# A change to a kernel

A Trainium2 kernel in Tile for eight cores. Each change is traced through the code before it is run; then its result is given, and at the end why.

## The inputs

From the reference program:

~~~python
kernel_name = 'mk_audio_tower_d1_tok_audfeat512_r4_853c15'
~~~

The reference program's inputs, by name, type and shape, before any split over the cores:

~~~text
x: bfloat16 [8, 64, 1000]
L0_tok_W1: bfloat16 [202, 808]
L0_tok_b1: bfloat16 [808]
L0_tok_W2: bfloat16 [808, 128]
L0_tok_b2: bfloat16 [128]
L0_attn_A: bfloat16 [32, 32]
L0_attn_B: bfloat16 [32, 128]
L0_attn_C: bfloat16 [128, 32]
L0_attn_D: bfloat16 [128]
L0_attn_log_dt: bfloat16 [128]
L0_attn_W_out: bfloat16 [128, 128]
L0_attn_b_out: bfloat16 [128]
L0_ffn_Wuz: bfloat16 [256, 128]
L0_ffn_buz: bfloat16 [256]
L0_ffn_Wwz: bfloat16 [256, 256]
L0_ffn_bwz: bfloat16 [256]
L0_ffn_Wur: bfloat16 [256, 128]
L0_ffn_bur: bfloat16 [256]
L0_ffn_Wwr: bfloat16 [256, 256]
L0_ffn_bwr: bfloat16 [256]
L0_ffn_Wu: bfloat16 [256, 128]
L0_ffn_bu: bfloat16 [256]
L0_ffn_Ww: bfloat16 [256, 256]
L0_ffn_bw: bfloat16 [256]
L0_ffn_Wo: bfloat16 [128, 256]
L0_ffn_bo: bfloat16 [128]
~~~

## The kernel

This version passes the check below. Lines that stand in the diff are not repeated here, as marked.

~~~python
import numpy as np
import ml_dtypes
import concourse.bass as bass
import concourse.tile as tile
from concourse import mybir
DT = mybir.dt
AF = mybir.ActivationFunctionType
OP = mybir.AluOpType
ET = mybir.EngineType
F32, F16, BF = DT.float32, DT.float16, DT.bfloat16
L = 320
CHUNKS = [(0, 16), (16, 32), (32, 64), (64, 128), (128, 192), (192, 256), (256, 320)]
NDBL = 19
PI = float(np.pi)
def input_shard_spec():
    return {"x": (("core_a", "core_b", "hbm"), None, None)}
def _dft_table():
    n = np.arange(200)[:, None].astype(np.float64)
    k = np.arange(101)[None, :].astype(np.float64)
    ph = 2 * np.pi * ((n * k) % 200) / 200
    c, s = np.cos(ph), -np.sin(ph)
    s[:, 0] = 0.0
    s[:, 100] = 0.0
    out = np.zeros((128, 2, 2, 2, 101), ml_dtypes.bfloat16)
    for i, m in enumerate((c, s)):
        hi = m.astype(ml_dtypes.bfloat16)
        lo = (m - hi.astype(np.float64)).astype(ml_dtypes.bfloat16)
        for j, w in enumerate((hi, lo)):
            out[:, 0, j, i] = w[:128]
            out[:72, 1, j, i] = w[128:]
    ident = np.eye(128, dtype=ml_dtypes.bfloat16)
    return np.concatenate([ident, out.reshape(128, -1)], axis=1)
def kernel(tc, ins, outs):
    nc = tc.nc
    from contextlib import ExitStack
    with ExitStack() as es:
        sb = es.enter_context(tc.sbuf_pool(name="sb", bufs=1))
        def T(shape, dt, name):
            return sb.tile(shape, dt, name=name)
        mm = nc.tensor.matmul
        V, A_, G = nc.vector, nc.scalar, nc.gpsimd
        table = nc.inline_tensor(_dft_table(), name="dfttab")
        tab = T([128, 128 + 808], BF, "tab")
        x_sb = T([128, 3, 256], BF, "x_sb")
        xr = ins["x"][:, :, :].flatten().rearrange("(t p) -> t p", p=200)
        ld = T([128, 128], BF, "ld")
        a_bf = T([32, 32], BF, "a_bf")
        b_bf = T([32, 128], BF, "b_bf")
        c_bf = T([128, 32], BF, "c_bf")
        d_bf = T([128, 1], BF, "d_bf")
        w1a = T([102, 808], BF, "w1a")
        w1b = T([101, 808], BF, "w1b")
        w2 = T([101, 8, 128], BF, "w2")
        b2bc = T([128, 128], BF, "b2bc")
        bobc = T([128, 128], BF, "bobc")
        wout = T([128, 128], BF, "wout")
        wn = {k: T([128, 2, 256], BF, "wn" + k) for k in "rzc"}
        un = {k: T([128, 2, 128], BF, "un" + k) for k in "rzc"}
        won = T([128, 256], BF, "won")
        biasL = T([128, 3, 256], BF, "biasL")
        boP = T([128, 128], BF, "boP")
        ab16, an16 = T([102, L], F16, "ab16"), T([101, L], F16, "an16")
        ones = T([128, 128], BF, "ones")
        nhalf = T([128, 1], F32, "nhalf")
        tiny = T([128, 1], F32, "tiny")
        G.memset(nhalf[:], -0.5)
        G.memset(tiny[:], 1e-30)
        G.memset(x_sb[:, :, 200:256], 0.0)
        G.memset(x_sb[64:128, 2, 0:200], 0.0)
        G.memset(ab16[96:102, :], 1.0 / 32)
        G.memset(boP[:], 0.0)
        G.memset(biasL[:], 0.0)
        G.memset(ones[:], 1.0)
# ... lines 74 to 82 stand in the diff
        sp.dma_start(out=w1a[0:101, :], in_=ins["L0_tok_W1"][0:101, :])
        sp.dma_start(out=w1a[101:102, :], in_=ins["L0_tok_b1"][:].unsqueeze(0))
        sp.dma_start(out=w2[:], in_=ins["L0_tok_W2"][:, :].rearrange("(c p) d -> p c d", p=101))
        sp.dma_start(out=b2bc[:], in_=ins["L0_tok_b2"][:].partition_broadcast(128))
        sp.dma_start(out=b_bf[:], in_=ins["L0_attn_B"][:, :])
        sp.dma_start(out=wout[:], in_=ins["L0_attn_W_out"][:, :])
        sp.dma_start(out=c_bf[:], in_=ins["L0_attn_C"][:, :])
        sp.dma_start(out=d_bf[:], in_=ins["L0_attn_D"][:].unsqueeze(1))
        sp.dma_start(out=bobc[:], in_=ins["L0_attn_b_out"][:].partition_broadcast(128))
        for k in "rzc":
            sp.dma_start(out=wn[k][:], in_=ins["L0_ffn_Ww" + suf[k]][:, :].rearrange("(h p) d -> p h d", p=128))
            sp.dma_start(out=un[k][:], in_=ins["L0_ffn_Wu" + suf[k]][:, :].rearrange("(h p) d -> p h d", p=128))
        for i, k in enumerate("rzc"):
            sp.dma_start(out=biasL[0:1, i, :], in_=ins["L0_ffn_bu" + suf[k]][:].unsqueeze(0))
            sp.dma_start(out=biasL[1:2, i, :], in_=ins["L0_ffn_bw" + suf[k]][:].unsqueeze(0))
        sp.dma_start(out=won[:], in_=ins["L0_ffn_Wo"][:, :])
        sp.dma_start(out=boP[0:1, :], in_=ins["L0_ffn_bo"][:].unsqueeze(0))
        idb = tab[:, 0:128]
        dft = tab[:, 128:].rearrange("p (k j i f) -> p k j i f", k=2, j=2, i=2)
        id16 = T([128, 128], F16, "id16")
        id32 = T([32, 32], F32, "id32")
        I2 = T([32, 32], F32, "I2")
        pk = es.enter_context(tc.psum_pool(name="pk", bufs=1))
        U = pk.tile([128, 512], F32, name="U")
        X = pk.tile([128, 512], F32, name="X")
        pro = ExitStack()
# ... lines 109 to 117 stand in the diff
        Rm = [T([32, 32], F32, f"Rm{i}") for i in range(3)]
        Pm = [T([32, 32], F32, f"Pm{i}") for i in range(2)]
        AbT, BbT = T([128, 128], F16, "AbT"), T([128, 128], F16, "BbT")
        b32 = T([32, 128], F32, "b32")
        qR, qP = pR[:32, 0:32], pP[:32, 0:32]
# ... lines 123 to 175 stand in the diff
        h = T([128, 3, 128], F32, "h")
        hb2 = T([128, 3, 128], F32, "hb2")
        x1 = T([128, 3, 128], F16, "x1")
        x1T = T([128, 384], F16, "x1T")
        nj = (128, 128, 64)
        def layernorm(dst, src, nm, eng=None):
            n = src.shape[0]
            p0 = src.base_partition() if callable(src.base_partition) else src.base_partition
            st = T([128, 6], F32, "st" + nm)
            ag = T([128, 2], F32, "ag" + nm)
            rs = T([128, 1], F32, "rs" + nm)
            ve = T([128, 1], F32, "ve" + nm)
            sl = slice(p0, p0 + n)
            ops = [
                lambda: V.bn_stats(st[sl, :], src),
                lambda: V.bn_aggr(ag[sl, :], st[sl, :]),
                lambda: V.tensor_scalar(ve[sl, :], ag[sl, 1:2], 1e-5, None, op0=OP.add),
                lambda: G.tensor_tensor(rs[sl, :], ve[sl, :], nhalf[sl, :], op=OP.pow),
                lambda: (eng or V).tensor_scalar(dst, src, ag[sl, 0:1], rs[sl, 0:1], op0=OP.subtract, op1=OP.mult),
            ]
            return ops
        slices = ((0, 128, (0,)), (128, L, (1, 2)))
        f = {}
# ... lines 199 to 313 stand in the diff
        hist = T([128, L + 1, 4], F32, "hist")
        V.memset(hist[:, 0, :], 0.0)
        hv = lambda t: hist[:, t, :].rearrange("p (m i) -> p m i", i=2)[:, :, 1]
        hs16 = T([128, 2, 384], F16, "hs16")
        G.memset(hs16[:], 0.0)
        WS = T([128, 2, 256], F16, "WS")
        two = lambda n, dt: [T([128, 2], dt, n + str(i)) for i in range(2)]
        z, rh = two("z", F32), two("rh", F16)
        four = lambda n: [T([128, 2, 2], F32, n + str(i)) for i in range(2)]
        om, cv = four("om"), four("cv")
        for t in om:
            G.memset(t[:], 0.0)
        flat = lambda x: x[:].rearrange("p m i -> p (m i)")
        c16 = two("c16", F16)
        vp = [T([128, 2, 2], F16, f"vp{i}") for i in range(2)]
        h1 = T([128, 3, 128], F32, "h1")
        x2 = [T([128, 128], F16, f"x2_{i}") for i in range(2)]
        for t in x2:
            G.memset(t[:], 0.0)
        x2T = [T([128, 64], F16, f"x2T_{i}") for i in range(2)]
        o32 = T([128, 128], F32, "o32")
        mine = T([128, 3, 128], BF, "mine")
        G.memset(mine[:], 0.0)
        started = set()
        def wmm(bank, col, w, kh, m, rhs):
            mm(bank[m][:, col:col + 1], w[:, kh, m * 128:(m + 1) * 128], rhs, start=False, stop=True, skip_group_check=True)
        def ssm_mm(k):
            if 0 < k < L:
                mm(U[:, k:k + 1], AbT[:], S[:, k - 1:k], start=False, stop=True, skip_group_check=True)
        def ssm_act(k):
            if k < L:
                A_.activation(S[:, k:k + 1], U[:, k:k + 1], AF.Tanh)
        def bulk(ci, which):
            t0, t1 = CHUNKS[ci]
            for i, k in enumerate("rzc"):
                if k not in which:
                    continue
                for m in range(2):
                    bk = PB[k][m]
                    st = (k, m) not in started
                    started.add((k, m))
                    mm(bk[:, t0:t1], UW[:, i, m * 128:(m + 1) * 128], x2T[ci % 2][:, 0:t1 - t0], start=st, stop=False, skip_group_check=True)
                    mm(bk[:, t0:t1], biasL[:, i, m * 128:(m + 1) * 128], ones[:, 0:t1 - t0], start=False, stop=True, skip_group_check=True)
        def post(ci):
            t0, t1 = CHUNKS[ci]
            j = t0 // 128
            p1 = t1 - j * 128
            p0 = 0 if t1 <= 32 else t0 - j * 128
            sl = slice(p0, p1)
            hh = h1[sl, j, :]
            xx = x2[ci % 2]
            ln = layernorm(xx[sl, :], hh, f"b{ci}", G)
            off = t0 - j * 128
            def a_mm():
                mm(X[:, 0:128], S[:, j * 128:(j + 1) * 128], WCT[:], start=True, stop=True)
            def a_add():
                V.tensor_tensor(hh, X[sl, 0:128], hb2[sl, j, :], op=OP.add)
            def tr():
                mm(X[:, 0:t1 - t0], xx[:], id16[:, off:off + t1 - t0], start=True, stop=True)
            def cp():
                A_.activation(x2T[ci % 2][:, 0:t1 - t0], X[:, 0:t1 - t0], AF.Copy)
            return [
                [("pe", a_mm), ("dve", a_add)],
                [("dve", ln[0])],
                [("dve", ln[1])],
                [("dve", ln[2])],
                [("pool", ln[3]), ("pool", ln[4])],
                [("pe", tr)],
                [("act", cp), ("pe", lambda: bulk(ci, "r"))],
                [("pe0", lambda: bulk(ci, "c")), ("pe", lambda: bulk(ci, "z"))],
            ]
        def outp(t0, t1):
            j = t0 // 128
            sl = slice(t0 - j * 128, t1 - j * 128)
            def cv():
                A_.activation(hs16[:, :, t0:t1], hist[:, t0 + 1:t1 + 1, :].rearrange("p t (m i) -> p m t i", i=2)[:, :, :, 1], AF.Copy)
            def om_():
                for kh in range(2):
                    mm(X[:, 0:128], hs16[:, kh, j * 128:(j + 1) * 128], WoT[:, kh, :], start=(kh == 0), stop=False)
                mm(X[:, 0:128], ones[:], boP[:], start=False, stop=True)
            def sg():
                A_.activation(o32[sl, :], X[sl, 0:128], AF.Sigmoid)
            def ad():
                G.tensor_tensor(mine[sl, j, :], o32[sl, :], h1[sl, j, :], op=OP.add)
            return [[("act", cv)], [("pe", om_)], [("act", sg)], [("pool", ad)]]
        sched = {}
        def place(start, items):
            for i, it in enumerate(items):
                for slot, f in it:
                    sched.setdefault((start + i, slot), []).append(f)
        def run(t, slot):
            for f in sched.get((t, slot), []):
# ... lines 406 to 415 stand in the diff
            CC = ps.tile([128, 2, 512], F32, name="CC")
            ZZ = ps.tile([128, 2, 512], F32, name="ZZ")
            PB = {k: (b[:, 0, :], b[:, 1, :]) for k, b in (("r", RR), ("c", CC), ("z", ZZ))}
            for it in post(0):
                for s in ("act", "pe", "pe0", "dve", "dve0", "pool"):
                    for slot, f in it:
                        if slot == s:
                            f()
            cur = nssm
            ci = 1
            tnow = 0
# ... lines 427 to 432 stand in the diff
                a, b = t % 2, 1 - t % 2
                RP = slice(408 + 2 * a, 410 + 2 * a)
                if t > 0:
                    for kh in range(2):
                        for m in range(2):
                            wmm(PB["r"], t, WS, kh, m, c16[b][:, kh:kh + 1])
                    ssm_act(cur)
                    cur += 1
                    for kh in range(2):
                        V.tensor_tensor(vp[b][:, kh, 1:2], om[b][:, kh, 1:2], c16[b][:, kh:kh + 1], op=OP.mult)
                    V.tensor_tensor_scan(hist[:, t, :], flat(om[b]), flat(cv[b]), 0.0, op0=OP.mult, op1=OP.add)
                    for kh, m in ((0, 1), (1, 0), (1, 1)):
                        wmm(PB["z"], t, W["z"], kh, m, vp[b][:, kh, 0:1])
                    ssm_mm(cur)
                    for kh in range(2):
                        for m in range(2):
                            wmm(PB["z"], t, W["z"], kh, m, vp[b][:, kh, 1:2])
                    A_.activation(RR[:, 0, RP], RR[:, :, t], AF.Sigmoid)
                    ssm_act(cur)
                    cur += 1
                    run(t, "dve0")
                    V.tensor_tensor(rh[a][:], RR[:, 0, RP], hv(t), op=OP.mult)
                A_.activation(om[a][:, 0, 1:2], ZZ[:, 0, t:t + 1], AF.Sigmoid, scale=-1.0)
                A_.activation(z[a][:], ZZ[:, :, t], AF.Sigmoid)
                A_.activation(om[a][:, 1, 1:2], ZZ[:, 1, t:t + 1], AF.Sigmoid, scale=-1.0)
                G.tensor_tensor(vp[a][:, :, 0], z[a][:], hv(t), op=OP.mult)
                G.tensor_tensor(cv[a][:, :, 1], z[a][:], hv(t), op=OP.mult)
                run(t, "pool")
                run(t, "pe0")
                ssm_mm(cur)
                if t > 0:
                    for m in range(2):
                        for kh in range(2):
                            wmm(PB["c"], t, W["c"], kh, m, rh[a][:, kh:kh + 1])
                if t < L - 1:
                    A_.activation(WS[:, 0, 192:256], W["r"][:, 0, 192:256], AF.Copy, scale=om[a][:, 0, 1:2])
                run(t, "act")
                for m in range(2):
                    A_.activation(c16[a][:, m:m + 1], PB["c"][m][:, t:t + 1], AF.Tanh)
                A_.activation(cv[a][:, :, 0], CC[:, :, t], AF.Tanh)
                run(t, "pe")
                if t < L - 1:
                    run(t, "dve")
                    V.tensor_scalar(WS[:, 0, 0:192], W["r"][:, 0, 0:192], om[a][:, 0, 1:2], None, op0=OP.mult)
                    V.tensor_scalar(WS[:, 1, :], W["r"][:, 1, :], om[a][:, 1, 1:2], None, op0=OP.mult)
                    for kh in range(2):
                        for m in range(2):
                            wmm(PB["r"], t + 1, W["r"], kh, m, vp[a][:, kh, 0:1])
                    wmm(PB["z"], t + 1, W["z"], 0, 0, vp[a][:, 0, 0:1])
                else:
                    run(t, "dve")
            a = (L - 1) % 2
            V.tensor_tensor_scan(hist[:, L, :], flat(om[a]), flat(cv[a]), 0.0, op0=OP.mult, op1=OP.add)
            for t in range(L, L + 8):
                for s in ("pe0", "act", "pe", "dve", "dve0", "pool"):
                    run(t, s)
            for it in outp(256, 320):
                for slot, f in it:
                    f()
        every = T([128, 8, 384], BF, "every")
        with tc.collective(replica_groups=[list(range(8))], shared_outs=[every[:]], sems=1) as cc:
            (recv,) = cc.sems
            cc.remote_dma_broadcast_einops(every[:], mine[:].rearrange("p a b -> p (a b)"), remote_sem=recv, repeat="R p f -> S p R f")
            cc.wait_inc(recv, 16, acquire=[every[:]])
        out = outs[0]
        ev = every[:].rearrange("p r (j d) -> p r j d", j=3)
        for j in range(2):
            (nc.sync if j else nc.scalar).dma_start(out=out[:, j * 128:(j + 1) * 128, :].rearrange("r p d -> p r d"), in_=ev[:, :, j, :])
        nc.sync.dma_start(out=out[:, 256:320, :].rearrange("r p d -> p r d"), in_=ev[:64, :, 2, :])
~~~

## The check

Each version is built for the chip and then run in the instruction-level simulator with its race detector on. The run must end, and the outputs must be finite and agree with the reference within bounds. A version can fail by a data race, a semaphore race, a deadlock, NaN or inf, wrong values, a read of memory that it has not written, or a refusal by the build. The simulator fills memory that was never written with NaN and refuses most reads of bytes that still belong to an earlier tile. Tile gives a tile its slot at its first write; tiles of one tag take their slots in the order in which the code first writes them, while other ready work may be reordered; a deadlock over slots is found when the kernel is built.

## Change 1, to the kernel above

~~~diff
--- before.py
+++ after.py
@@ -74,9 +74,10 @@
         suf = {"r": "r", "z": "z", "c": ""}
         sp, ac = nc.sync, nc.scalar
         sp.dma_start(out=ld[:], in_=ins["L0_attn_log_dt"][:].partition_broadcast(128))
-        ac.dma_start(out=tab[:], in_=table[:, :])
+        ac.dma_start(out=tab[:, 0:128], in_=table[:, 0:128])
         sp.dma_start(out=x_sb[:, 0, 0:200], in_=xr[0:128, :])
         sp.dma_start(out=a_bf[:], in_=ins["L0_attn_A"][:, :])
+        sp.dma_start(out=tab[:, 128:], in_=table[:, 128:])
         sp.dma_start(out=x_sb[:, 1, 0:200], in_=xr[128:256, :])
         sp.dma_start(out=x_sb[:64, 2, 0:200], in_=xr[256:320, :])
         sp.dma_start(out=w1b[:], in_=ins["L0_tok_W1"][101:202, :])
@@ -109,9 +110,8 @@
         pp = pro.enter_context(tc.psum_pool(name="pp", bufs=1))
         pR, pP, pRE, pIM, pH0, pH1 = [pp.tile([128, 512], F32, name="q" + n) for n in ("R", "P", "RE", "IM", "H0", "H1")]
         plan = []
-        def at(t, *fns):
-            for fn in fns:
-                plan.append((t, len(plan), fn))
+        def op(eng, dur, fn, r, w, pr, rel=0.0):
+            plan.append((eng, dur, fn, tuple(r.split()), tuple(w.split()), pr, rel))
         e, dts, mh = T([128, 128], F32, "e"), T([128, 1], F32, "dts"), T([128, 2], F32, "mh")
         M, Msq, Mq, MqT, Xm, XT, Zm, invT = [T([32, 32], F32, n) for n in ("M", "Msq", "Mq", "MqT", "Xm", "XT", "Zm", "invT")]
         ss, Dr = T([32, 1], F32, "ss"), T([32, 1], F32, "Dr")
@@ -123,53 +123,60 @@
         AX = mybir.AxisListType.X
         G.memset(AbT[:], 0.0)
         G.memset(BbT[:], 0.0)
-        at(11.1, lambda: A_.activation(e[:], ld[:], AF.Exp),
-           lambda: V.tensor_copy(id32[:], tab[:32, 0:32]),
-           lambda: V.tensor_scalar(e[:], e[:], 1e-4, 1.0, op0=OP.max, op1=OP.min),
-           lambda: V.reduce_sum(dts[:], e[:], axis=AX),
-           lambda: V.tensor_scalar(mh[:, 0:1], dts[:], -0.5 / 128, None, op0=OP.mult),
-           lambda: V.scalar_tensor_tensor(M[:], a_bf[:], mh[:32, 0:1], id32[:], op0=OP.mult, op1=OP.add),
-           lambda: V.tensor_tensor(Msq[:], M[:], M[:], op=OP.mult),
-           lambda: V.reduce_sum(ss[:], Msq[:], axis=AX),
-           lambda: G.tensor_tensor(Dr[:], ss[:], nhalf[:32, :], op=OP.pow))
-        at(13.5, lambda: V.tensor_scalar(mh[:, 1:2], dts[:], 1.0 / 128, None, op0=OP.mult),
-           lambda: V.tensor_scalar(I2[:], id32[:], 2.0, None, op0=OP.mult))
-        at(14.1, lambda: V.tensor_scalar(Mq[:], M[:], Dr[:, 0:1], None, op0=OP.mult),
-           lambda: V.transpose(MqT[:], Mq[:]))
-        TA = 14.7
-        at(TA, lambda: mm(qR, MqT[:], MqT[:], start=True, stop=True),
-           lambda: V.scalar_tensor_tensor(Rm[0][:], qR, -1.0 / 32, id32[:], op0=OP.mult, op1=OP.add),
-           lambda: V.tensor_tensor(Pm[0][:], Rm[0][:], id32[:], op=OP.add))
-        DA = 0.604
+        def vop(dur, fn, r, w, pr=0, rel=0.0):
+            op("DVE", dur, fn, r, w, pr, rel)
+        def pop(dur, fn, r, w, pr=0, rel=0.0):
+            op("PE", dur, fn, r, w, pr, rel)
+        def aop(dur, fn, r, w, pr=0, rel=0.0):
+            op("ACT", dur, fn, r, w, pr, rel)
+        def gop(dur, fn, r, w, pr=0, rel=0.0):
+            op("POOL", dur, fn, r, w, pr, rel)
+        scr = T([128, 2], F32, "scr")
+        gop(0.23, lambda: G.tensor_copy(id16[:], idb), "", "id16", 3, 12.0)
+        gop(0.23, lambda: G.tensor_copy(b32[:], b_bf[:]), "", "b32", 3, 16.0)
+        aop(0.2, lambda: A_.activation(e[:], ld[:], AF.Exp), "", "e tbl", 0, 11.0)
+        vop(0.085, lambda: V.tensor_copy(id32[:], tab[:32, 0:32]), "", "id32", 0, 11.4)
+        vop(0.135, lambda: V.tensor_scalar(e[:], e[:], 1e-4, 1.0, op0=OP.max, op1=OP.min), "e", "e")
+        vop(0.2, lambda: V.reduce_sum(dts[:], e[:], axis=AX), "e", "dts")
+        vop(0.07, lambda: V.tensor_scalar(mh[:, 0:1], dts[:], -0.5 / 128, None, op0=OP.mult), "dts", "mh0")
+        vop(0.163, lambda: V.scalar_tensor_tensor(M[:], a_bf[:], mh[:32, 0:1], id32[:], op0=OP.mult, op1=OP.add), "mh0 id32", "M")
+        vop(0.1, lambda: V.tensor_tensor(Msq[:], M[:], M[:], op=OP.mult), "M", "Msq")
+        vop(0.1, lambda: V.reduce_sum(ss[:], Msq[:], axis=AX), "Msq", "ss")
+        gop(0.505, lambda: G.tensor_tensor(Dr[:], ss[:], nhalf[:32, :], op=OP.pow), "ss", "Dr")
+        vop(0.07, lambda: V.tensor_scalar(mh[:, 1:2], dts[:], 1.0 / 128, None, op0=OP.mult), "dts", "mh1", 3)
+        vop(0.085, lambda: V.tensor_scalar(I2[:], id32[:], 2.0, None, op0=OP.mult), "id32", "I2", 3)
+        vop(0.146, lambda: V.tensor_scalar(Mq[:], M[:], Dr[:, 0:1], None, op0=OP.mult), "M Dr", "Mq")
+        vop(0.1, lambda: V.transpose(MqT[:], Mq[:]), "Mq", "MqT")
+        pop(0.107, lambda: mm(qR, MqT[:], MqT[:], start=True, stop=True), "MqT", "qR")
+        vop(0.1, lambda: V.scalar_tensor_tensor(Rm[0][:], qR, -1.0 / 32, id32[:], op0=OP.mult, op1=OP.add), "qR id32", "R0")
+        vop(0.1, lambda: V.tensor_tensor(Pm[0][:], Rm[0][:], id32[:], op=OP.add), "R0 id32", "P0")
+        def upd(k):
+            b = (k + 1) % 3
+            pop(0.107, lambda: mm(qP, Rm[b][:], Pm[k % 2][:], start=True, stop=True), f"R{b} P{k % 2}", "qP")
+            vop(0.102, lambda: V.tensor_tensor(Pm[1 - k % 2][:], qP, Pm[k % 2][:], op=OP.add), f"qP P{k % 2}", f"P{1 - k % 2}")
         def dbl(k):
             a, b = k % 3, (k + 1) % 3
-            t = TA + DA * (k + 1)
-            at(t, lambda: mm(qR, Rm[a][:], Rm[a][:], start=True, stop=True))
+            pop(0.107, lambda: mm(qR, Rm[a][:], Rm[a][:], start=True, stop=True), f"R{a}", "qR")
             if k > 0:
-                upd(k - 1, t + 0.01)
-            at(t + 0.29, lambda: V.tensor_copy(Rm[b][:], qR))
-        def upd(k, t):
-            b = (k + 1) % 3
-            at(t, lambda: mm(qP, Rm[b][:], Pm[k % 2][:], start=True, stop=True))
-            at(t + 0.3, lambda: V.tensor_tensor(Pm[1 - k % 2][:], qP, Pm[k % 2][:], op=OP.add))
+                upd(k - 1)
+            vop(0.098, lambda: V.tensor_copy(Rm[b][:], qR), "qR", f"R{b}")
         for k in range(NDBL):
             dbl(k)
-        TE = TA + DA * (NDBL + 1)
-        upd(NDBL - 1, TE)
+        upd(NDBL - 1)
         P = Pm[NDBL % 2]
+        pn = f"P{NDBL % 2}"
         pB = pR[:, 64:96]
-        at(TE + 0.6, lambda: mm(qR, Mq[:], P[:], start=True, stop=True),
-           lambda: mm(qP, P[:], Mq[:], start=True, stop=True),
-           lambda: V.tensor_scalar(Xm[:], qR, 1.0 / 32, None, op0=OP.mult),
-           lambda: V.tensor_scalar(XT[:], qP, 1.0 / 32, None, op0=OP.mult))
-        at(TE + 1.2, lambda: mm(qR, MqT[:], Xm[:], start=True, stop=True),
-           lambda: V.tensor_tensor(Zm[:], I2[:], qR, op=OP.subtract))
-        at(TE + 1.8, lambda: mm(qP, Zm[:], XT[:], start=True, stop=True),
-           lambda: V.tensor_scalar(invT[:], qP, Dr[:, 0:1], None, op0=OP.mult))
-        at(TE + 2.4, lambda: mm(pB, b32[:], invT[:], start=True, stop=True),
-           lambda: V.scalar_tensor_tensor(AbT[:32, 0:32], invT[:], 2.0, id32[:], op0=OP.mult, op1=OP.subtract),
-           lambda: V.tensor_scalar(BbT[:, 0:32], pB, mh[:, 1:2], None, op0=OP.mult))
-        TS = TE + 3.1
+        pop(0.107, lambda: mm(qR, Mq[:], P[:], start=True, stop=True), "Mq " + pn, "qR")
+        pop(0.107, lambda: mm(qP, P[:], Mq[:], start=True, stop=True), "Mq " + pn, "qP")
+        vop(0.098, lambda: V.tensor_scalar(Xm[:], qR, 1.0 / 32, None, op0=OP.mult), "qR", "Xm")
+        vop(0.098, lambda: V.tensor_scalar(XT[:], qP, 1.0 / 32, None, op0=OP.mult), "qP", "XT")
+        pop(0.107, lambda: mm(qR, MqT[:], Xm[:], start=True, stop=True), "MqT Xm", "qR")
+        vop(0.102, lambda: V.tensor_tensor(Zm[:], I2[:], qR, op=OP.subtract), "I2 qR", "Zm")
+        pop(0.107, lambda: mm(qP, Zm[:], XT[:], start=True, stop=True), "Zm XT", "qP")
+        vop(0.158, lambda: V.tensor_scalar(invT[:], qP, Dr[:, 0:1], None, op0=OP.mult), "qP Dr", "invT")
+        pop(0.107, lambda: mm(pB, b32[:], invT[:], start=True, stop=True), "b32 invT", "qR")
+        vop(0.102, lambda: V.scalar_tensor_tensor(AbT[:32, 0:32], invT[:], 2.0, id32[:], op0=OP.mult, op1=OP.subtract), "invT id32", "AbT")
+        vop(0.158, lambda: V.tensor_scalar(BbT[:, 0:32], pB, mh[:, 1:2], None, op0=OP.mult), "qR mh1", "BbT")
         xT = T([128, 2, 384], BF, "xT")
         xb = X[:, :].bitcast(BF)
         g16 = T([101, 8, L], F16, "g16")
@@ -199,115 +206,197 @@
         for q, (a, b, js) in enumerate(slices):
             for n in ("re2", "im2", "xa", "sx", "sy", "s", "r", "den", "rec", "w", "at", "iq", "m", "q0"):
                 f[n, q] = T([101, b - a], F32, f"{n}_{q}")
-        def dftmm(dst, i, a, b):
-            c = 0
-            for kh in range(2):
-                for j in range(2):
-                    mm(dst, dft[:, kh, j, i, :], xT[:, kh, a:b], start=(c == 0), stop=(c == 3))
-                    c += 1
-        def tok(q, tx, tc_, td, tq, ts, tr, txa, tsx, tsy, tden, tiq, trec, tw, tat, tan, tab_):
-            a, b, js = slices[q]
-            o, n = (0, 128) if q == 0 else (256, 256)
-            RE, IM = pRE[:101, a:b], pIM[:101, a:b]
-            F = lambda nm: f[nm, q][:]
-            for kh in range(2):
-                for i, j in enumerate(js):
-                    at(tx[i], lambda kh=kh, i=i, j=j: nc.tensor.transpose(xb[:, o + kh * n + i * 128:o + kh * n + i * 128 + 128], x_sb[:, j, kh * 128:kh * 128 + 128], idb))
-            at(tc_, lambda: A_.activation(xT[:, :, a:a + n], xb[:, o:o + 2 * n].rearrange("p (k c) -> p k c", k=2), AF.Copy))
-            at(td, lambda: dftmm(RE, 0, a, b), lambda: dftmm(IM, 1, a, b))
-            at(tq, lambda: A_.activation(F("re2"), RE, AF.Square), lambda: A_.activation(F("im2"), IM, AF.Square))
-            at(ts, lambda: (V if q == 0 else G).tensor_tensor(F("s"), F("re2"), F("im2"), op=OP.add))
-            at(txa, lambda: A_.activation(F("xa"), RE, AF.Abs))
-            at(tr, lambda: A_.activation(F("r"), F("s"), AF.Sqrt))
-            at(tsx, lambda: A_.activation(F("sx"), RE, AF.Sign, bias=tiny[:101, 0:1]))
-            at(tsy, lambda: A_.activation(F("sy"), IM, AF.Sign, bias=tiny[:101, 0:1]),
-               lambda: G.tensor_tensor(F("m"), F("sy"), F("sx"), op=OP.mult),
-               lambda: G.tensor_tensor(F("q0"), F("sy"), F("m"), op=OP.subtract))
-            at(tab_, lambda: A_.activation(ab16[0:101, a:b], F("r"), AF.Copy, scale=1.0 / 32))
-            at(tden, lambda: V.scalar_tensor_tensor(F("den"), F("r"), 1e-30, F("xa"), op0=OP.max, op1=OP.add))
-            at(tiq, lambda: V.tensor_tensor(F("iq"), IM, F("sx"), op=OP.mult))
-            for i, t in enumerate(trec):
-                at(t, lambda i=i: V.reciprocal(f["rec", q][:, i * 64:i * 64 + 64], f["den", q][:, i * 64:i * 64 + 64]))
-            at(tw, lambda: V.tensor_tensor(F("w"), F("iq"), F("rec"), op=OP.mult))
-            at(tat, lambda: A_.activation(F("at"), F("w"), AF.Arctan))
-            at(tan, lambda: V.scalar_tensor_tensor(an16[:, a:b], F("q0"), PI / 4, F("at"), op0=OP.mult, op1=OP.add))
-        def w1(q, t0, dt_, lag):
-            a, b, js = slices[q]
-            for m in range(8):
-                pm = (pH0, pH1, pRE, pIM)[m % 4][:101, 0:b - a]
-                er = T([101, b - a], F32, f"er{q}{m}")
-                at(t0 + dt_ * m, lambda m=m, pm=pm: mm(pm, w1a[:, m * 101:(m + 1) * 101], ab16[:, a:b], start=True, stop=False),
-                   lambda m=m, pm=pm: mm(pm, w1b[:, m * 101:(m + 1) * 101], an16[:, a:b], start=False, stop=True))
-                at(t0 + dt_ * m + 0.4, lambda pm=pm, er=er: A_.activation(er[:], pm, AF.Erf, scale=float(32 / np.sqrt(2))))
-                at(t0 + dt_ * m + lag, lambda m=m, pm=pm, er=er: V.scalar_tensor_tensor(g16[:, m, a:b], er[:], 1.0, pm, op0=OP.add, op1=OP.mult))
-        def w2ln(j, t):
+        class Tok:
+            def __init__(self, q):
+                self.q = q
+                self.a, self.b, self.js = slices[q]
+                self.pr = (1, 2)[q]
+                self.n = self.b - self.a
+                self.RE, self.IM = pRE[:101, self.a:self.b], pIM[:101, self.a:self.b]
+            def F(self, nm):
+                return f[nm, self.q][:]
+            def N(self, names):
+                return " ".join(x if x in ("pRE", "pIM", "X", "tbl") else f"{x}.{self.q}" for x in names.split())
+            def go(self, kind, dur, fn, r, w, rel=0.0):
+                op(kind, dur, fn, self.N(r), self.N(w), self.pr, rel)
+            def front(self):
+                q, a, b, js, F, RE, IM, go = self.q, self.a, self.b, self.js, self.F, self.RE, self.IM, self.go
+                o, n = (0, 128) if q == 0 else (256, 256)
+                def tr():
+                    for i, j in enumerate(js):
+                        for kh in range(2):
+                            nc.tensor.transpose(xb[:, o + kh * n + i * 128:o + kh * n + i * 128 + 128], x_sb[:, j, kh * 128:kh * 128 + 128], idb)
+                def dftmm(dst, i):
+                    c = 0
+                    for kh in range(2):
+                        for j in range(2):
+                            mm(dst, dft[:, kh, j, i, :], xT[:, kh, a:b], start=(c == 0), stop=(c == 3))
+                            c += 1
+                go("PE", 0.214 * len(js), tr, "", "X", (11.8, 12.9)[q])
+                go("ACT", 0.05 + n * 2 / 1200, lambda: A_.activation(xT[:, :, a:a + n], xb[:, o:o + 2 * n].rearrange("p (k c) -> p k c", k=2), AF.Copy), "X", "xT")
+                go("PE", self.n * 4 / 1200, lambda: dftmm(RE, 0), "xT", "pRE", (12.6, 12.6)[q])
+                go("PE", self.n * 4 / 1200, lambda: dftmm(IM, 1), "xT", "pIM")
+                d = 0.05 + self.n / 1200
+                go("ACT", d, lambda: A_.activation(F("re2"), RE, AF.Square), "pRE", "re2")
+                go("ACT", d, lambda: A_.activation(F("im2"), IM, AF.Square), "pIM", "im2")
+                if q == 0:
+                    go("DVE", 0.06 + self.n / 960, lambda: V.tensor_tensor(F("s"), F("re2"), F("im2"), op=OP.add), "re2 im2", "s")
+                else:
+                    go("POOL", 0.544, lambda: G.tensor_tensor(F("s"), F("re2"), F("im2"), op=OP.add), "re2 im2", "s")
+                go("ACT", d, lambda: A_.activation(F("xa"), RE, AF.Abs), "pRE", "xa")
+            def root(self):
+                F, go = self.F, self.go
+                d = 0.095 + self.n / 1200
+                go("ACT", d, lambda: A_.activation(F("r"), F("s"), AF.Sqrt), "s tbl", "r")
+            def mid(self):
+                q, a, b, F, RE, IM, go = self.q, self.a, self.b, self.F, self.RE, self.IM, self.go
+                d, dv, dp = 0.145 + self.n / 1200, 0.065 + self.n / 960, (0.41, 0.546)[q]
+                go("DVE", dv, lambda: V.scalar_tensor_tensor(F("den"), F("r"), 1e-30, F("xa"), op0=OP.max, op1=OP.add), "r xa", "den")
+                for i in range(self.n // 64):
+                    sl = slice(i * 64, i * 64 + 64)
+                    go("DVE", 0.469, lambda sl=sl: V.reciprocal(f["rec", q][:, sl], f["den", q][:, sl]), "den", f"rec{i}")
+                go("ACT", d, lambda: A_.activation(F("sx"), RE, AF.Sign, bias=tiny[:101, 0:1]), "pRE", "sx")
+                go("DVE", dv, lambda: V.tensor_tensor(F("iq"), IM, F("sx"), op=OP.mult), "pIM sx", "iq")
+                go("DVE", dv, lambda: V.tensor_tensor(F("w"), F("iq"), F("rec"), op=OP.mult), "iq " + " ".join(f"rec{i}" for i in range(self.n // 64)), "w")
+                go("ACT", d, lambda: A_.activation(F("sy"), IM, AF.Sign, bias=tiny[:101, 0:1]), "pIM", "sy")
+                go("POOL", dp, lambda: G.tensor_tensor(F("m"), F("sy"), F("sx"), op=OP.mult), "sx sy", "m")
+                go("POOL", dp, lambda: G.tensor_tensor(F("q0"), F("sy"), F("m"), op=OP.subtract), "sy m", "q0")
+                go("ACT", d - 0.05, lambda: A_.activation(ab16[0:101, a:b], F("r"), AF.Copy, scale=1.0 / 32), "r", "ab16")
+            def arc(self):
+                a, b, F, go = self.a, self.b, self.F, self.go
+                d, dv = 0.095 + self.n / 1200, 0.065 + self.n / 960
+                go("ACT", d, lambda: A_.activation(F("at"), F("w"), AF.Arctan), "w tbl", "at")
+                go("DVE", dv, lambda: V.scalar_tensor_tensor(an16[:, a:b], F("q0"), PI / 4, F("at"), op0=OP.mult, op1=OP.add), "q0 at", "an16")
+            def w1(self):
+                q, a, b = self.q, self.a, self.b
+                pr = (1, 4)[q]
+                for m in range(8):
+                    bi = m % 4
+                    pm = (pH0, pH1, pRE, pIM)[bi][:101, 0:b - a]
+                    bn = ("pH0", "pH1", "pRE", "pIM")[bi]
+                    er = T([101, b - a], F32, f"er{q}{m}")
+                    def mms(m=m, pm=pm):
+                        mm(pm, w1a[:, m * 101:(m + 1) * 101], ab16[:, a:b], start=True, stop=False)
+                        mm(pm, w1b[:, m * 101:(m + 1) * 101], an16[:, a:b], start=False, stop=True)
+                    op("PE", self.n * 2 / 1200, mms, f"ab16.{q} an16.{q} w1b", bn, pr)
+                    op("ACT", 0.05 + self.n / 1200, lambda pm=pm, er=er: A_.activation(er[:], pm, AF.Erf, scale=float(32 / np.sqrt(2))), bn + " tbl", f"er{m}.{q}", pr)
+                    op("DVE", 0.065 + self.n / 960, lambda m=m, pm=pm, er=er: V.scalar_tensor_tensor(g16[:, m, a:b], er[:], 1.0, pm, op0=OP.add, op1=OP.mult), f"er{m}.{q} {bn}", f"g{m}.{q}", pr)
+        def w2ln(j):
             n = nj[j]
+            q = min(j, 1)
+            pr = (1, 4, 4)[j]
             ph = (pH0, pH1, pRE)[j][:n, 384:512]
+            bn = ("pH0", "pH1", "pRE")[j]
             tb = X[:, 448:512].bitcast(F16)
             for m in range(8):
-                at(t, lambda m=m: mm(ph, g16[:, m, j * 128:j * 128 + n], w2[:, m, :], start=(m == 0), stop=(m == 7)))
+                op("PE", 0.107, lambda m=m: mm(ph, g16[:, m, j * 128:j * 128 + n], w2[:, m, :], start=(m == 0), stop=(m == 7)), f"g{m}.{q} {bn}", bn, pr, 18.0)
             ln = layernorm(x1[:n, j, :], h[:n, j, :], f"a{j}")
-            at(t + 1.1, lambda: V.scalar_tensor_tensor(h[:n, j, :], ph, 16.0, b2bc[:n, :], op0=OP.mult, op1=OP.add))
-            at(t + 1.5, ln[0], lambda: G.tensor_tensor(hb2[:n, j, :], h[:n, j, :], bobc[:n, :], op=OP.add))
-            at(t + 1.9, ln[1])
-            at(t + 2.2, ln[2], ln[3])
-            at(t + 3.0, ln[4])
-            at(t + 3.5, lambda: nc.tensor.transpose(tb[:, 0:n], x1[:n, j, :], id16[:n, :n]),
-               lambda: A_.activation(x1T[:, j * 128:j * 128 + n], tb[:, 0:n], AF.Copy))
-        def hbd(j, t):
-            n = nj[j]
-            at(t, lambda: mm(X[:n, 384:512], x1T[:, j * 128:j * 128 + n], WDT[:], start=True, stop=True),
-               lambda: V.tensor_tensor(hb2[:n, j, :], X[:n, 384:512], hb2[:n, j, :], op=OP.add))
-        tok(0, tx=(11.9,), tc_=12.3, td=12.8, tq=13.65, ts=13.97, txa=13.9, tr=14.25, tsx=15.5, tsy=16.2, tab_=16.25,
-            tden=TA + DA + 0.35, tiq=TA + DA * 5 + 0.3, trec=(TA + DA * 2 + 0.35, TA + DA * 3 + 0.35), tw=TA + DA * 5 + 0.35, tat=18.2, tan=TA + DA * 7 + 0.35)
-        tok(1, tx=(13.0, 13.1), tc_=13.3, td=13.7, tq=15.55, ts=15.6, txa=16.9, tr=16.4, tsx=17.0, tsy=18.7, tab_=18.5,
-            tden=TA + DA * 6 + 0.35, tiq=TA + DA * 6 + 0.36, trec=(TA + DA * 8 + 0.35, TA + DA * 13 + 0.35, TA + DA * 14 + 0.35),
-            tw=TA + DA * 15 + 0.35, tat=TA + DA * 15 + 0.8, tan=TA + DA * 16 + 0.35)
-        at(13.4, lambda: V.tensor_scalar(w1b[:], w1b[:], 1.0 / 16, None, op0=OP.mult))
-        at(15.0, lambda: G.tensor_copy(id16[:], idb))
-        at(18.0, lambda: G.tensor_copy(b32[:], b_bf[:]))
-        w1(0, TA + DA * 8 - 0.1, DA / 2, 0.85)
-        w2ln(0, TA + DA * 13 + 0.15)
-        w1(1, TA + DA * 17, 0.43, 0.9)
-        TB1 = TA + DA * 17 + 4.4
-        w2ln(1, TB1)
-        w2ln(2, TB1 + 0.9)
+            op("DVE", 0.202, lambda: V.scalar_tensor_tensor(h[:n, j, :], ph, 16.0, b2bc[:n, :], op0=OP.mult, op1=OP.add), bn, f"h{j}", pr)
+            op("DVE", 0.202, ln[0], f"h{j}", f"st{j}", pr)
+            op("POOL", 0.383, lambda: G.tensor_tensor(hb2[:n, j, :], h[:n, j, :], bobc[:n, :], op=OP.add), f"h{j}", f"hb{j}", pr + 1)
+            op("DVE", 0.075, ln[1], f"st{j}", f"ag{j}", pr)
+            op("DVE", 0.069, ln[2], f"ag{j}", f"ve{j}", pr)
+            op("POOL", 0.505, ln[3], f"ve{j}", f"rs{j}", pr)
+            op("DVE", 0.256, ln[4], f"rs{j} ag{j} h{j}", f"x1{j}", pr)
+            op("PE", 0.107, lambda: nc.tensor.transpose(tb[:, 0:n], x1[:n, j, :], id16[:n, :n]), f"x1{j} id16", "X", pr)
+            op("ACT", 0.158, lambda: A_.activation(x1T[:, j * 128:j * 128 + n], tb[:, 0:n], AF.Copy), "X", f"xt{j}", pr)
         W = {k: T([128, 2, 256], BF, "W" + k) for k in "rzc"}
         UW = T([128, 3, 256], BF, "UW")
         WoT, wtT = T([128, 2, 128], BF, "WoT"), T([128, 128], BF, "wtT")
         WDT, WCT = T([128, 128], F16, "WDT"), T([128, 128], F16, "WCT")
         d32 = T([128, 1], F32, "d32")
-        def wprep(k, t):
+        def wprep(k, rel):
             for ih in range(2):
                 for oh in range(2):
-                    at(t + 0.11 * (2 * ih + oh), lambda ih=ih, oh=oh: nc.tensor.transpose(xb[:, ih * 256 + oh * 128:ih * 256 + oh * 128 + 128], wn[k][:, oh, ih * 128:(ih + 1) * 128], idb))
-            at(t + 0.7, lambda: A_.activation(W[k][:].rearrange("p a b -> p (a b)"), xb[:, 0:512], AF.Copy))
-        def uprep(t):
+                    op("PE", 0.107, lambda ih=ih, oh=oh: nc.tensor.transpose(xb[:, ih * 256 + oh * 128:ih * 256 + oh * 128 + 128], wn[k][:, oh, ih * 128:(ih + 1) * 128], idb), "", "X", 3, rel)
+            op("ACT", 0.478, lambda: A_.activation(W[k][:].rearrange("p a b -> p (a b)"), xb[:, 0:512], AF.Copy), "X", "W" + k, 3)
+        def uprep(rel):
             for i, k in enumerate("rzc"):
                 for oh in range(2):
-                    at(t + 0.11 * (2 * i + oh), lambda i=i, k=k, oh=oh: nc.tensor.transpose(xb[:, i * 256 + oh * 128:i * 256 + oh * 128 + 128], un[k][:, oh, :], idb))
-            at(t + 0.9, lambda: A_.activation(UW[:].rearrange("p a b -> p (a b)"), xb[:, 0:768], AF.Copy))
-        def oprep(t):
+                    op("PE", 0.107, lambda i=i, k=k, oh=oh: nc.tensor.transpose(xb[:, i * 256 + oh * 128:i * 256 + oh * 128 + 128], un[k][:, oh, :], idb), "", "X", 3, rel)
+            for i in range(3):
+                op("ACT", 0.264, lambda i=i: A_.activation(UW[:, i, :], xb[:, i * 256:(i + 1) * 256], AF.Copy), "X", f"UW{i}", 3)
+        def oprep(rel):
             for kh in range(2):
-                at(t, lambda kh=kh: nc.tensor.transpose(xb[:, kh * 128:kh * 128 + 128], won[:, kh * 128:(kh + 1) * 128], idb))
-            at(t, lambda: nc.tensor.transpose(xb[:, 256:384], wout[:], idb))
-            at(t + 0.6, lambda: A_.activation(wtT[:], xb[:, 256:384], AF.Copy),
-               lambda: A_.activation(WoT[:].rearrange("p a b -> p (a b)"), xb[:, 0:256], AF.Copy),
-               lambda: G.tensor_copy(d32[:], d_bf[:]))
-            at(t + 1.0, lambda: mm(X[:32, 256:384], c_bf[:], wtT[:], start=True, stop=True))
-            at(t + 1.1, lambda: G.tensor_scalar(WDT[:], wtT[:], d32[:, 0:1], None, op0=OP.mult))
-            at(t + 1.35, lambda: V.tensor_copy(WCT[:32, :], X[:32, 256:384]))
-        wprep("r", 21.3)
-        wprep("z", 22.7)
-        wprep("c", 24.1)
-        uprep(25.4)
-        oprep(27.2)
-        hbd(0, TS + 0.6)
-        hbd(1, TB1 + 5.0)
-        hbd(2, TB1 + 5.6)
+                op("PE", 0.107, lambda kh=kh: nc.tensor.transpose(xb[:, kh * 128:kh * 128 + 128], won[:, kh * 128:(kh + 1) * 128], idb), "", "X", 3, rel)
+            op("PE", 0.107, lambda: nc.tensor.transpose(xb[:, 256:384], wout[:], idb), "", "X", 3, rel)
+            op("ACT", 0.158, lambda: A_.activation(wtT[:], xb[:, 256:384], AF.Copy), "X", "wtT", 3)
+            op("ACT", 0.264, lambda: A_.activation(WoT[:].rearrange("p a b -> p (a b)"), xb[:, 0:256], AF.Copy), "X", "WoT", 3)
+            op("POOL", 0.124, lambda: G.tensor_copy(d32[:], d_bf[:]), "", "d32", 3, rel)
+            op("PE", 0.107, lambda: mm(X[:32, 256:384], c_bf[:], wtT[:], start=True, stop=True), "wtT", "X", 3)
+            op("POOL", 0.574, lambda: G.tensor_scalar(WDT[:], wtT[:], d32[:, 0:1], None, op0=OP.mult), "wtT d32", "WDT", 3)
+            op("DVE", 0.198, lambda: V.tensor_copy(WCT[:32, :], X[:32, 256:384]), "X", "WCT", 3)
+        def hb_mm(j):
+            n = nj[j]
+            mm(X[:n, 384:512], x1T[:, j * 128:j * 128 + n], WDT[:], start=True, stop=True)
+        def hb_add(j):
+            n = nj[j]
+            V.tensor_tensor(hb2[:n, j, :], X[:n, 384:512], hb2[:n, j, :], op=OP.add)
         uB = lambda a, b: mm(U[:, a:b], BbT[:], x1T[:, a:b], start=(a == 0), stop=True, skip_group_check=True)
-        at(TS, lambda: uB(0, 128))
-        at(TB1 + 5.5, lambda: uB(128, L))
+        t0, t1 = Tok(0), Tok(1)
+        t0.front()
+        t1.front()
+        aop(1.335, lambda: A_.activation(scr[:, 0:1], nhalf[:], AF.Sqrt, scale=-1.0), "im2.0", "tbl", 1)
+        t0.root()
+        t1.root()
+        aop(1.335, lambda: A_.activation(scr[:, 1:2], nhalf[:], AF.Sigmoid), "", "tbl", 1)
+        vop(0.279, lambda: V.tensor_scalar(w1b[:], w1b[:], 1.0 / 16, None, op0=OP.mult), "", "w1b", 1, 13.8)
+        t0.mid()
+        t1.mid()
+        t0.arc()
+        t0.w1()
+        w2ln(0)
+        wprep("r", 21.0)
+        wprep("z", 22.0)
+        wprep("c", 23.2)
+        oprep(25.5)
+        uprep(24.5)
+        t1.arc()
+        t1.w1()
+        pop(0.107, lambda: uB(0, 128), "BbT xt0", "U")
+        pop(0.107, lambda: hb_mm(0), "xt0 WDT", "X", 3)
+        vop(0.202, lambda: hb_add(0), "X hb0", "hb0", 3)
+        def emit_plan():
+            n = len(plan)
+            deps = [set() for _ in range(n)]
+            lw, rd = {}, {}
+            for i, (eng, dur, fn, r, w, pr, rel) in enumerate(plan):
+                for x in r:
+                    if x in lw:
+                        deps[i].add((lw[x], 1))
+                for x in w:
+                    if x in lw:
+                        deps[i].add((lw[x], 0))
+                    for k in rd.get(x, ()):
+                        if k != i:
+                            deps[i].add((k, 0))
+                for x in r:
+                    rd.setdefault(x, []).append(i)
+                for x in w:
+                    lw[x] = i
+                    rd[x] = []
+            lat = {"PE": 0.197, "ACT": 0.165, "DVE": 0.145, "POOL": 0.2}
+            end, free, order = {}, dict.fromkeys(lat, 0.0), []
+            todo = list(range(n))
+            while todo:
+                cand = []
+                for i in todo:
+                    if all(d in end for d, _ in deps[i]):
+                        eng, dur, fn, r, w, pr, rel = plan[i]
+                        t = max([rel, free[eng]] + [end[d] + (0.0 if plan[d][0] == eng and (eng == "PE" or not raw) else lat[plan[d][0]]) for d, raw in deps[i]])
+                        cand.append((t, pr, i))
+                t0, p0, i0 = min(cand)
+                best = min((p, t, i) for t, p, i in cand if t <= t0 + 0.03 and plan[i][0] == plan[i0][0])
+                p, t, i = best
+                for t2, p2, i2 in cand:
+                    if plan[i2][0] == plan[i][0] and p2 < p and p2 <= 1 and t2 < t + plan[i][1] - (0.1 if p2 == 0 else 0.2):
+                        p, t, i = p2, t2, i2
+                eng, dur = plan[i][0], plan[i][1]
+                end[i] = free[eng] = t + dur
+                order.append((t, len(order), i))
+                todo.remove(i)
+            for t, _, i in sorted(order):
+                plan[i][2]()
         S = T([128, 384], F16, "S")
         G.memset(S[:], 0.0)
         G.memset(WCT[:], 0.0)
@@ -406,10 +495,13 @@
                 f()
         nssm = CHUNKS[0][1]
         for k in range(nssm):
-            at(TS + 0.4 + 0.424 * k, lambda k=k: ssm_mm(k), lambda k=k: ssm_act(k))
+            if k:
+                pop(0.027, lambda k=k: ssm_mm(k), "S AbT U", "U")
+            aop(0.052, lambda k=k: ssm_act(k), "U", "S")
+        w2ln(1)
+        w2ln(2)
         with tc.manual_schedule(engines={ET.PE, ET.Activation, ET.DVE, ET.Pool}):
-            for t, _, fn in sorted(plan, key=lambda p: p[:2]):
-                fn()
+            emit_plan()
             pro.close()
             ps = es.enter_context(tc.psum_pool(name="ps", bufs=1))
             RR = ps.tile([128, 2, 512], F32, name="RR")
@@ -427,6 +519,7 @@
             for ci in range(1, len(CHUNKS)):
                 done = (CHUNKS[ci][1] - nssm + 1) // 2
                 place(done, post(ci))
+            place(1, [[("pe", lambda: uB(128, L))], [("pe", lambda: hb_mm(1))], [("dve", lambda: hb_add(1))], [("pe", lambda: hb_mm(2))], [("dve", lambda: hb_add(2))]])
             for t0 in range(0, 256, 64):
                 place(t0 + 66 if t0 + 66 + 4 <= L else L, outp(t0, t0 + 64))
             for t in range(L):
~~~

### Trace

1. The diff, in order.
 - DMA hunk: `tab` arrives in two pieces, `[:, 0:128]` on the scalar queue and `[:, 128:]` on sync.
 - `at(t, fn)` becomes `op(eng, dur, fn, r, w, pr, rel)`, with resources given as names.
 - The inverse chain uses banks qR and qP and tiles Rm[3], Pm[2], Mq, invT, AbT, BbT. New tile `scr` [128,2].
 - `class Tok` (front, root, mid, arc, w1) uses banks X, pRE, pIM, pH0, pH1.
 - `w2ln`, `wprep`, `oprep`, `uprep` use X and bank columns 384:512. The UW copy is split in three.
 - `emit_plan` orders the list from the names.
 - `uB(128, L)`, `hb_mm(1/2)` and `hb_add(1/2)` move into the loop through `place(1, ...)`.
 - The ssm warm-up becomes `pop`/`aop` entries.

2. The DMA split. Columns 0:128 and 128:936 cover all of `tab`. `idb` and `id32` read the first piece and `dft` reads the second. Both pieces are issued before any reader is traced, so every byte has a writer.

3. Can `emit_plan` emit a reader before its writer? A writer i depends on `lw[x]` and on all of `rd[x]`; a reader depends on `lw[x]`. Dependencies always point to lower indices, so `cand` is never empty. The start is `max(rel, free, end[d]+...)`, which is at least `end[d]`, and every `dur` is positive. `sorted(order)` therefore puts each producer strictly first. The priority swap only chooses a later t on one engine, and `free` moves with it. Named edges hold. What remains is whether any true dependency has no name, or has its writer later in the list than its reader.

4. Inverse chain, by hand. k=0: mm on R0 writes qR, the copy writes R1. k=1: mm on R1 writes qR (after the k=0 copy has read it); `upd(0)` uses b=1: R1 and P0 give qP, then P1. k=2: R2 writes qR; `upd(1)` reads R2 and P1 and writes P0. Rm[0] is rewritten by k=2's copy, whose WAR edges cover the readers of R0. Last: `upd(18)` has b=19%3=1, matching dbl(18)'s copy to R1; it reads P0 and writes P1, and `P = Pm[19%2]` with `pn` = P1. The chain agrees.

5. The tail of the chain: `pB = pR[:, 64:96]` lies in qR's bank and is named qR in its write and in BbT's read. The write waits for Zm's read of qR. `b32` is named and written by its own Pool entry. `mh0` and `mh1` share tile mh in separate columns, and I2, Dr, MqT are all named.

6. Tok. For q=0 X holds bf16 0:256; for q=1 it holds 256:768. Name X stays unscoped, so t1's transposes wait for t0's copy. t0's RE is pRE columns 0:128 and t1's is 128:320. Does t1's `start=True` on pRE damage t0's columns, which `t0.mid` reads later for `sx`? The PSUM page of the Trainium skill says first_mm clears bits and not data over the bank. t0's four-matmul group is complete, because `dftmm` is one entry, so the values stay.

7. `w1(0)` overwrites pRE and pIM columns 0:128 from m=2. Both `mid` calls precede it in the list and read under the names pRE and pIM, so WAR edges hold it back. `w1b` scaling, `ab16.q` and `an16.q` are named; row 101 of ab16 comes from the memset outside the plan. For m=4, pH0 is written only after m=0's erf and g have read it.

8. Can a w1(1) `start=True` fall between the eight accumulating matmuls of `w2ln(0)`, both in pH0? That would clear the has_written bits and drop partial sums. Each w2 matmul reads and writes `bn`, forming a chain; w1(1) m=0 comes later in the list, so its edges reach the m=7 matmul and the `h0` evacuation. In the other direction w2's m=0 waits for the pH0 readers of w1(0) m=4. `w2ln(1)` on pH1 and `w2ln(2)` on pRE are appended after t1.w1, with the same chain. The groups cannot interleave within a bank.

9. The X users after that: x1 transpose/copy, wprep r, z, c, oprep, uprep, `hb_mm(0)`, then w2ln(1) and w2ln(2). Every one names X, so each copy completes before the next overwrite. In oprep the c_bf product waits for the wtT and WoT copies; WDT names wtT and d32; id16 is named by the x1 transposes. The three UW copies cover 768 columns, 256 each. `hb0` has writer and reader names.

10. Ssm warm-up: U is written by uB(0,128), whose `start=True` clears the bank's bits. `ssm_act(0)` reads U and writes S. For k=1, `ssm_mm` reads S, AbT, U and writes U; `ssm_act(1)` follows. k=15 ends the warm-up. The memsets of S, WCT, AbT and BbT are traced immediately, before `emit_plan` writes into them.

11. Moved work: t=1 `pe` is uB(128,320); t=2 and t=4 are hb_mm(1) and hb_mm(2); t=3 and t=5 their adds. x1T 128:320 is written inside the plan. uB's `start=False` finds bits cleared by uB(0,128), so it overwrites. The first use of U column 128 comes when cur reaches 128, near t=57. hb2 j=1 is first needed by post(4) at (192-16+1)//2=88. Does any X user fall on t=2 to 5? post(1) starts at 8 and outp at 66; post(0) ran before the loop. X columns 384:512 are free then.

12. Names and legality. `f` is rebound at kernel level by `for slot, f in it`, but only after `emit_plan` has run all lambdas that index the dict. t0/t1 are local in `emit_plan`, and Tok keeps its state in self. The new Activation into `scr` computes Sqrt of 0.5 from nhalf, which is finite, and Sigmoid. No Pool entry touches PSUM. All pp users are emitted before `pro.close()`. Space grows by one tiny tile.

13. Same-bank engine pairs, such as PE and ACT on X or U, keep program order and remain within tracked tiles. No missing name was found. The riskiest new access is the w2ln accumulation sharing pH0 with w1; it closes on the entry that both reads and writes `bn`. The forecast is that the version passes.

Verdict before the run: it passes the check (chance of passing: 87 in 100).

### Result

The version passed the check.

## Why change 1 passed

A near version read memory that it had not written, or went out of bounds:

~~~text
concourse.bass_interp.WorkerFailure: Worker process crashed during simulation: 1 (exit code 1), 2 (exit code 1), 3 (exit code 1), 4 (exit code 1), 5 (exit code 1), 6 (exit code 1), 7 (exit code 1), 8 (exit code 1)
Worker 1 raised RuntimeError: Attempt to read data for sbuf tensor b32_200 (id: 56) accessed memory that's uninitialized
(The other workers' errors are in this exception's `raised`, and on stderr.)
~~~

From that version to this one:

~~~diff
--- before.py
+++ after.py
@@ -133,4 +133,6 @@
             op("POOL", dur, fn, r, w, pr, rel)
         scr = T([128, 2], F32, "scr")
+        gop(0.23, lambda: G.tensor_copy(id16[:], idb), "", "id16", 3, 12.0)
+        gop(0.23, lambda: G.tensor_copy(b32[:], b_bf[:]), "", "b32", 3, 16.0)
         aop(0.2, lambda: A_.activation(e[:], ld[:], AF.Exp), "", "e tbl", 0, 11.0)
         vop(0.085, lambda: V.tensor_copy(id32[:], tab[:32, 0:32]), "", "id32", 0, 11.4)
@@ -176,7 +178,4 @@
         vop(0.102, lambda: V.scalar_tensor_tensor(AbT[:32, 0:32], invT[:], 2.0, id32[:], op0=OP.mult, op1=OP.subtract), "invT id32", "AbT")
         vop(0.158, lambda: V.tensor_scalar(BbT[:, 0:32], pB, mh[:, 1:2], None, op0=OP.mult), "qR mh1", "BbT")
-        gop(0.23, lambda: G.tensor_copy(id16[:], idb), "", "id16", 3, 12.0)
-        gop(0.23, lambda: G.tensor_copy(b32[:], b_bf[:]), "", "b32", 3, 16.0)
-        plan.insert(-3, plan.pop())
         xT = T([128, 2, 384], BF, "xT")
         xb = X[:, :].bitcast(BF)
~~~

The weak place is the read of `b32` by `mm(pB, b32[:], invT[:], ...)`. `emit_plan` builds edges by list position: a reader waits for `lw[x]`, the last writer named earlier in `plan`. A reader with no earlier writer gets no edge for that name, and a writer listed later waits for that reader. This rule comes from the code.

Here `gop(0.23, lambda: G.tensor_copy(b32[:], b_bf[:]), ...)` is the second entry of the plan, far ahead of the matmul, so the matmul depends on it.

In the near version the copy of `b32` was appended after `BbT`, then moved by `plan.insert(-3, plan.pop())`. After the pop the list ended with the pB matmul, `AbT`, `BbT` and `id16`. Index -3 inserts before the `AbT` entry, just after the matmul that reads `b32`. That matmul therefore had no writer, and the copy had to follow it, whatever its time 16.0.

The message names `b32_200` as uninitialized. It does not name the instruction; the reader is the pB matmul, the only printed reader of `b32`. The `id16` copy, still ahead of `w2ln`, was not affected.

On a chip. No chip run of this version is shown, and a pass in the simulator leaves that open.

The trace in hindsight. The forecast was right. Step 3 decided it, with its finding that every dependency points to a lower index and that a reader waits for `lw[x]`. Step 5 applied it to `b32` only as "named and written by its own Pool entry". It did not say that this entry stands ahead of the matmul, which is what the near version broke. Step 13 named the w2ln accumulation as the riskiest access; the shown run points to `b32` instead. One detail of step 12 is false: `emit_plan` assigns only `t0`, and `t1` does not occur in it. Nothing turns on this, since the `Tok` calls that use the kernel's `t0` and `t1` have all been made by then. Recounted: `upd(18)` uses 19 % 3 = 1, post(4) starts at 177 // 2 = 88, and uB(128, L) runs at t=1. The pass settles the missing-name doubt for this simulator run.

To carry over. Where a plan derives its edges from the order of appended entries, check for each named read that the writing entry stands earlier in the list. Recount by hand any `insert` with a negative index, after the `pop`.
